# A change to a kernel

A Trainium2 kernel in raw Bass. Each change is traced through the code before it is run; then its result is given, and at the end why.

## The inputs

From the reference program:

~~~python
kernel_name = 'mk_adj_preln_d4_adj_r2_f03cf6'
~~~

The reference program's inputs, by name, type and shape:

~~~text
x: float32 [4096, 128]
adj: float32 [4096, 4096]
L0_gnn_W: float32 [128, 128]
L0_gnn_b: float32 [128]
L1_gnn_W: float32 [128, 128]
L1_gnn_b: float32 [128]
L2_gnn_weight: float32 [128, 128]
L2_gnn_a_l: float32 [128]
L2_gnn_a_r: float32 [128]
L2_gnn_b: float32 [128]
L3_gnn_gat_W: float32 [3, 128, 128]
L3_gnn_gat_a: float32 [3, 256, 1]
L3_gnn_edge_Wih: float32 [384, 128]
L3_gnn_edge_Whh: float32 [384, 128]
L3_gnn_edge_bih: float32 [384]
L3_gnn_edge_bhh: float32 [384]
L3_gnn_node_Wih: float32 [384, 128]
L3_gnn_node_Whh: float32 [384, 128]
L3_gnn_node_bih: float32 [384]
L3_gnn_node_bhh: float32 [384]
~~~

## The kernel

This version passes the check below. Parts that the changes do not touch are left out, as marked.

~~~python
from contextlib import ExitStack
import concourse.bass as bass
from concourse import mybir
from concourse.alu_op_type import AluOpType as ALU
ACT = mybir.ActivationFunctionType
AX = mybir.AxisListType
F32 = mybir.dt.float32
F32R = mybir.dt.float32r
BF16 = mybir.dt.bfloat16
I32 = mybir.dt.int32
P = 128
N = 4096
T = N // P
W = 512
# ... lines 15 to 22 stand in the diff
SLOPE = 0.2
LN2 = 0.6931471805599453
WINDOWS = P // (3 * HEADS)
STEP = 120.0
LIFT = 78.0
VCOLS = 3 * HEADS * WINDOWS
ECOLS = 3 * 2 * HEADS + 1
SCORES = 2 * HEADS
RING_OUT = 4
GROUPS = 4
AHEAD = 2
# ... lines 34 to 41 stand in the diff
PREP_HEAD, PREP_SIGN = 9, 8
SLOW_STEPS = 2 * HEADS
CELL_A, CELL_B = 3, 6
CELL_STEPS = 2 * CELL_B + 1
def at(c, step, off, size):
    if isinstance(c, int):
        return slice(step * c + off, step * c + off + size)
    return bass.ds(c * step + off, size)
class Steps:
    def __init__(self, eng, sem, k, c):
        self.eng, self.sem, self.k, self.base, self.n = eng, sem, k, c * k, 0
    def inc(self, instruction):
        self.n += 1
        instruction.then_inc(self.sem, 1)
    def link(self, instruction):
        self.inc(instruction)
        self.eng.wait_ge(self.sem, self.base + self.n)
    def done(self):
        assert self.n == self.k, (self.sem, self.n)
def over_chunks(eng, body):
    body(0, True)
    with eng.Fori(1, C) as c:
        body(c, False)
def over_chunks_deep(eng, body):
    body(0, False, False)
    body(1, True, False)
    with eng.Fori(2, C) as c:
        body(c, True, True)
def build(nc, x_d, rows_d, cols_d, diag_d, w_d, gru_d, col_d, row_d, out_d):
    with ExitStack() as ctx:
        def sb(name, shape, dt=F32):
            return ctx.enter_context(nc.sbuf_tensor(name, shape, dt))
        def sem(name):
            return ctx.enter_context(nc.semaphore(name))
# ... lines 76 to 78 left out
        bank = [ctx.enter_context(nc.psum_tensor(f"bank{i}", [P, W], F32)) for i in range(8)]
        a_lo = shared("a_lo", [P, G * UNIT], F32R)
        ring = sb("ring", [P, G * UNIT])
        x = sb("x", [P, N])
        s_hi = shared("s_hi", [P, N], F32R)
        reg1 = sb("reg1", [P, N])
        s_lo = shared("s_lo", [P, N], F32R)
# ... lines 86 to 88 left out
        a_hi = shared("a_hi", [P, 8192], F32R)
        work = sb("work", [P, 8192])
        half = sb("half", [P, W])
        outT = sb("outT", [P, W])
        hn = sb("hn", [P, W])
        hT = sb("hT", [P, W])
        wts = sb("wts", [P, 10 * P])
        gru = sb("gru", [P, 4 * 3 * P])
# ... lines 97 to 102 stand in the diff
        b2all = sb("b2all", [P, P])
        wel = sb("wel", [P, P])
        wlr = sb("wlr", [P, 2])
        wa = sb("wa", [P, SCORES])
        gb = sb("gb", [P, 8])
        dinv0 = sb("dinv0", [P, T])
        dinv1 = sb("dinv1", [P, T])
# ... lines 110 to 138 left out
        deg = reg4[:, 1024:1024 + 7 * T]
        def gunit(g):
            b = g % GBUFS
            return work[:, b * UNIT:(b + 1) * UNIT]
# ... lines 143 to 150 left out
        pmask = work[:, 0:UNIT].bitcast(BF16)
        mmask = work[:, UNIT:2 * UNIT].bitcast(BF16)
# ... lines 153 to 164 left out
        spare = ring[:, RING_OUT * UNIT:G * UNIT]
# ... lines 166 to 174 left out
        s_passed = sem("waits_passed")
        s_const, s_xin = sem("constants_loaded"), sem("x_loaded")
        s_rows = [sem(f"row_tile_loaded{i}") for i in range(4)]
        s_unit = [sem(f"unit_loaded{i}") for i in range(G)]
        s_pc, s_dc, s_pw, s_dw = sem("pool_constants"), sem("dve_constants"), sem("weights_made"), sem("weights_kept")
        s_degd, s_dega, s_degs = sem("degree_half_dve"), sem("degree_half_act"), sem("degree_steps")
        s_degr = sem("degree_root")
        NODE = ("deg", "agg0", "agg1", "gat")
        s_ln, s_root, s_hturn, s_hT, s_proj, s_pkeep = (
# ... lines 184 to 190 stand in the diff
        s_ahi, s_alo = ({p: sem(f"{p}_unit_{what}") for p in ("agg0", "agg1")} for what in ("high", "low"))
        PASSES = ("agg0", "agg1", "gat", "edge", "norm", "out")
        s_mm = {p: sem(f"{p}_unit_multiplied") for p in PASSES}
        s_half, s_sum, s_turn = ({p: sem(f"{p}_{what}") for p in PASSES[:5]}
                                 for what in ("half_kept", "sum_kept", "sum_turned"))
        s_cut = {p: sem(f"{p}_turned_kept") for p in ("edge", "norm")}
        s_mask = {p: sem(f"{p}_masks") for p in ("edge", "norm")}
        s_e02, s_hall = sem("gat_exponentials"), sem("gat_hT_stored")
        s_gmax, s_grelu, s_gexp, s_gy = sem("gat_max"), sem("gat_relu"), sem("gat_exp"), sem("gat_weights")
        s_gmm = s_mm["gat"]
        s_gdd, s_gdp, s_gden = sem("gat_den_dve"), sem("gat_den_pool"), sem("gat_den_summed")
        s_fix = {p: sem(f"{p}_diagonal_cleared") for p in ("edge", "norm", "out")}
        s_ee, s_prep, s_ptop, s_vexp = sem("edge_steps"), sem("prep_steps"), sem("prep_top"), sem("prep_exp")
        s_flag = sem("flag_ready")
        s_ne, s_nexp, s_nturn, s_nrow = sem("norm_steps"), sem("norm_exp"), sem("norm_rows_turned"), sem("norm_rows_kept")
        s_clamp, s_exp, s_y, s_used = sem("out_clamped"), sem("out_exp"), sem("out_weights"), sem("out_tile_used")
        s_slow = sem("out_negative_steps")
        s_gg, s_ggk, s_rr, s_rrk = sem("guards_spread"), sem("guards_kept"), sem("dens_spread"), sem("dens_kept")
        s_nk, s_es, s_esk = sem("out_sums_kept"), sem("edge_support"), sem("edge_support_kept")
        s_gm, s_ga, s_gv = sem("gates_multiplied"), sem("gates_tanh"), sem("gates_steps")
        s_ot, s_res, s_store = sem("out_turned"), sem("out_result"), sem("out_stored")
        def hold(eng):
            eng.sem_inc(s_passed, 1)
        def loaded(p, c, g):
            if p == "out":
                return s_unit[g % RING_OUT], c * 32 + (16 * C * 5 + 16 * (g // RING_OUT + 1))
            return s_unit[g], c * 16 + (16 * C * PASSES.index(p) + 16)
        def ring_at(p, g, off=0, size=UNIT):
            slot = g % RING_OUT if p == "out" else g
            return slice(slot * UNIT + off, slot * UNIT + off + size)
        last_reader = {"agg0": s_mm["agg0"], "agg1": s_mm["agg1"], "gat": s_gy,
                       "edge": s_mask["edge"], "norm": s_mask["norm"], "out": s_mm["out"]}
        block = ctx.enter_context(nc.Block())
        @block.sync
        def _(sp):
# ... lines 226 to 229 left out
            for s in range(4):
                sp.dma_start(ring[:, s * N:(s + 1) * N], rows_d[s * P:(s + 1) * P, :]).then_inc(s_rows[s], 16)
            with sp.Fori(1, C) as c:
                for s in range(4):
                    sp.wait_ge(s_degd, c * 4 + (s - 3))
                    sp.wait_ge(s_dega, c * 4 + (s - 3))
                    sp.dma_start(ring[:, s * N:(s + 1) * N], rows_d[at(c, W, s * P, P), :]).then_inc(s_rows[s], 16)
            def load(p, c, g):
                sp.dma_start(ring[:, ring_at(p, g)], cols_d[at(c, G * P, g * P, P), :]).then_inc(loaded(p, 0, g)[0], 16)
            before = None
            for p in PASSES:
                slots = RING_OUT if p == "out" else G
                for g in range(G):
                    if g >= slots:
                        sp.wait_ge(last_reader[p], g - slots + 1)
                    elif before is None:
                        sp.wait_ge(s_degd, T - 3 + g // 2)
                        sp.wait_ge(s_dega, T - 3 + g // 2)
                    else:
                        sp.wait_ge(last_reader[before], G * (C - 1) + g + 1)
                    load(p, 0, g)
                with sp.Fori(1, C) as c:
                    for g in range(G):
                        sp.wait_ge(last_reader[p], c * G + (g - slots + 1))
                        load(p, c, g)
                before = p
        @block.gpsimd
        def _(pool):
            pool.memset(ident[:, :], 0.0).then_inc(s_pc, 1)
            pool.memset(ones[:, :], 1.0).then_inc(s_pc, 1)
            pool.memset(grows[:, N:N + W], 0.0).then_inc(s_pc, 1)
# ... lines 261 to 273 stand in the diff
                for g in range(G):
                    for q in range(1, Q):
                        m = g * Q + q
                        y = gunit(g)[:, q * W:(q + 1) * W]
                        pool.wait_ge(s_gy, c * G + (g + 1))
                        if m == 1:
                            hold(pool)
                            pool.tensor_copy(den_p, y).then_inc(s_gdp, 1)
                        else:
                            pool.wait_ge(s_gdp, c * (T - G) + (g * (Q - 1) + q - 1))
                            pool.tensor_tensor(den_p, den_p, y, ALU.add).then_inc(s_gdp, 1)
            over_chunks(pool, gat_body)
        @block.scalar
        def _(act):
            def root(p, c):
                act.wait_ge(s_ln[p], c * LN_STEPS[p] + LN_ROOT[p])
                act.activation(rstd[:, Q:2 * Q], rstd[:, 0:Q], ACT.Sqrt).then_inc(s_root[p], 1)
            def keep_hT(p, c, first, func):
                act.wait_ge(s_hturn[p], c + 1)
                if not first:
                    act.wait_ge(s_proj[p], c)
                elif p != "deg":
                    act.wait_ge(s_proj[NODE[NODE.index(p) - 1]], C)
                act.activation(hT[:, :], bank[3][:, :], func).then_inc(s_hT[p], 1)
            def keep_half(p, c, first, m=P):
                act.wait_ge(s_mm[p], c * G + G // 2)
                if not first:
                    act.wait_ge(s_sum[p], c)
                elif p != "agg0":
                    act.wait_ge(s_sum[PASSES[PASSES.index(p) - 1]], C)
                act.activation(half[0:m, :], bank[0][0:m, :], ACT.Copy).then_inc(s_half[p], 1)
            def deg_body(c, first):
                for s in range(4):
# ... lines 307 to 309 left out
                    act.activation(work[:, 0:N // 2], ring[:, s * N + N // 2:(s + 1) * N], ACT.Copy,
                                   accum_out=degp[:, at(c, 2 * Q, 2 * s + 1, 1)]).then_inc(s_dega, 1)
                    if s == 0:
                        root("deg", c)
                    if s == 2:
                        keep_hT("deg", c, first, ACT.Relu)
            over_chunks(act, deg_body)
            act.wait_ge(s_degs, 3)
            act.activation(deg[:, 3 * T:5 * T], deg[:, T:3 * T], ACT.Sqrt).then_inc(s_degr, 1)
            def project_keep(p, c):
                act.wait_ge(s_proj[p], c + 1)
                if p == "agg0":
                    act.activation(reg3[:, at(c, W, 0, W)], bank[4][:, :], ACT.Identity,
                                   bias=cols[:, 0:1]).then_inc(s_pkeep[p], 1)
                else:
                    act.activation(reg3[:, at(c, W, 0, W)], bank[4][:, :], ACT.Copy)
                    act.activation(reg4[:, at(c, W, 0, W)], bank[5][:, :], ACT.Copy,
                                   scale=1 - SLOPE).then_inc(s_pkeep_act, 1)
            for p in ("agg0", "agg1"):
                def finish_hT(p, c):
                    act.wait_ge(s_hturn[p], c)
# ... lines 331 to 346 stand in the diff
                        elif g == 0:
# ... lines 348 to 357 stand in the diff
                if p == "agg0":
                    act.wait_ge(s_bn, 2)
                    act.activation(bnmv[:, 3:4], bnmv[:, 2:3], ACT.Sqrt).then_inc(s_bnroot, 1)
            act.wait_ge(s_pkeep["agg1"], C)
            elr_v = elr[:, :].rearrange("p (t h) -> p h t", h=2)
            act.activation(el02[:, :], elr_v[:, 0, :], ACT.Exp, scale=SLOPE).then_inc(s_e02, 1)
            act.activation(er02[:, :], elr_v[:, 1, :], ACT.Copy, scale=SLOPE).then_inc(s_e02, 1)
            act.activation(er08[:, :], elr_v[:, 1, :], ACT.Copy, scale=1 - SLOPE).then_inc(s_e02, 1)
            act.wait_ge(s_pkeep_act, C)
            act.wait_ge(s_e02, 3)
            act.wait_ge(s_mm["agg1"], G * C)
            def store_hT(c):
                act.wait_ge(s_hturn["gat"], c)
                act.wait_ge(s_proj["agg1"], C)
                act.wait_ge(s_proj["gat"], c - 1)
                act.activation(hT[:, :], bank[3][:, :], ACT.Copy).then_inc(s_hT["gat"], 1)
                act.activation(reg2[:, at(c, W, -W, W)], bank[3][:, :], ACT.Copy).then_inc(s_hall, 1)
            def gat_body(c, before, two_before):
                for g in range(G):
                    if before and g == 6:
                        root("gat", c - 1)
                    if two_before and g == 1:
                        store_hT(c - 1)
                    if g >= GBUFS or before:
# ... lines 382 to 384 left out
                    for q in (2, 3):
                        m = g * Q + q
                        act.activation(gunit(g)[:, q * W:(q + 1) * W], reg4[:, at(c, W, 0, W)], ACT.Relu,
# ... lines 388 to 394 left out
                    if g == 6:
                        keep_half("gat", c, not before)
            over_chunks_deep(act, gat_body)
            store_hT(C - 1)
            root("gat", C - 1)
            store_hT(C)
            def cut(p, c):
                act.wait_ge(s_turn[p], c + 1)
                if p == "edge":
                    act.activation(eraw[:, :], bank[2][:, 0:Q * ECOLS], ACT.Copy).then_inc(s_cut[p], 1)
                else:
                    act.activation(vcut, bank[2][:, 0:Q * VCOLS], ACT.Copy).then_inc(s_cut[p], 1)
            def edge_body(c, first):
                if not first:
                    if not isinstance(c, int):
                        act.wait_ge(s_ee, c * EDGE_STEPS - EDGE_STEPS)
                    cut("edge", c - 1)
                keep_half("edge", c, first, ECOLS)
# ... lines 413 to 422 left out
            def guard_rows(c):
                act.wait_ge(s_nturn, c + 1)
                act.activation(grows[:, at(c, W, 0, W)], bank[3][0:SCORES, :], ACT.Copy).then_inc(s_nrow, 1)
            def norm_body(c, first):
# ... lines 427 to 430 left out
                keep_half("norm", c, first, VCOLS)
# ... lines 432 to 440 left out
            def keep_guards(c):
                act.wait_ge(s_gg, c + 1)
                act.wait_ge(s_clamp, c * T)
                for k in range(HEADS):
                    last = act.activation(negg[:, k * W:(k + 1) * W], bank[SPREAD[k]][:, :], ACT.Copy)
                last.then_inc(s_ggk, 1)
            def keep_dens(c, first):
# ... lines 448 to 450 left out
                for k in range(HEADS):
                    last = act.activation(rden[:, k * W:(k + 1) * W], bank[5 + k][:, :], ACT.Copy)
                last.then_inc(s_rrk, 1)
            def keep_edge_support(c):
                act.wait_ge(s_es, c)
                act.wait_ge(s_gm, c * 2 - 2)
                act.activation(esT, bank[4][:, :], ACT.Copy, scale=1.0 / HEADS).then_inc(s_esk, 1)
# ... lines 458 to 466 left out
            def store(c):
                act.wait_ge(s_res, c)
                act.dma_start(out_d.rearrange("(t p) f -> p t f", p=P)[:, at(c, Q, -Q, Q), :],
# ... lines 470 to 501 left out
        def _(dve):
            def spread(ap, n, axis=2):
                shape = [P, ap.shape[1]]
                shape.insert(axis, n)
                return ap.unsqueeze(axis).to_broadcast(shape)
            s = Steps(dve, s_dc, 2, 0)
            for b in range(WINDOWS):
                dve.memset(wconst[:, b:b + 1], STEP * b + LIFT)
# ... lines 510 to 515 stand in the diff
            for cell in range(2):
                bi, bh = 9 + 6 * cell, 12 + 6 * cell
                dve.tensor_tensor(gb[:, 4 * cell:4 * cell + 2], cols[:, bi:bi + 2], cols[:, bh:bh + 2], ALU.add)
                dve.tensor_copy(gb[:, 4 * cell + 2:4 * cell + 3], cols[:, bi + 2:bi + 3])
                last = dve.tensor_copy(gb[:, 4 * cell + 3:4 * cell + 4], cols[:, bh + 2:bh + 3])
            s.link(last)
            s.done()
            gb_v = gb[:, :].rearrange("p (c g) -> p c g", g=4)[:, :, 0:2]
# ... lines 524 to 534 left out
            def norm_in(s, c):
                for q in range(Q):
                    last = dve.bn_stats(stats[:, q * 6:(q + 1) * 6], x[:, at(c, W, q * P, P)])
# ... lines 538 to 542 left out
                s.inc(dve.tensor_scalar(rstd[:, 0:Q], mv[:, 1:2 * Q:2], EPS, None, ALU.add))
            def norm_out(s, p, c, cc):
                dve.wait_ge(s_root[p], cc)
                s.link(dve.reciprocal(rstd[:, 2 * Q:3 * Q], rstd[:, Q:2 * Q]))
                for q in range(Q):
                    last = dve.tensor_scalar(hn[:, q * P:(q + 1) * P], x[:, at(c, W, q * P, P)],
                                             mv[:, 2 * q:2 * q + 1], rstd[:, 2 * Q + q:2 * Q + q + 1],
                                             ALU.subtract, ALU.mult)
                return last
            dve.wait_ge(s_xin, 16)
            def deg_body(c, first):
                s = Steps(dve, s_ln["deg"], LN_STEPS["deg"], c)
                for t in range(4):
                    if t == 0:
                        norm_in(s, c)
                    if t == 1:
                        if not first:
                            dve.wait_ge(s_hturn["deg"], c)
                        s.inc(norm_out(s, "deg", c, c + 1))
                        s.done()
                    dve.wait_ge(s_rows[t], c * 16 + 16)
                    dve.tensor_reduce(degp[:, at(c, 2 * Q, 2 * t, 1)], ring[:, t * N:t * N + N // 2],
                                      AX.X, ALU.add).then_inc(s_degd, 1)
                dve.wait_ge(s_proj["deg"], c + 1)
                dve.tensor_copy(reg3[:, at(c, W, 0, W)], bank[4][:, :]).then_inc(s_pkeep["deg"], 1)
# ... lines 568 to 572 left out
            s.link(dve.tensor_tensor(deg[:, 0:T], degp_v[:, 0, :], degp_v[:, 1, :], ALU.add))
            s.link(dve.tensor_scalar(deg[:, 0:T], deg[:, 0:T], 1.0, None, ALU.add))
            dve.tensor_scalar(deg[:, 2 * T:3 * T], deg[:, 0:T], 1.0e-30, None, ALU.max)
            s.inc(dve.scalar_tensor_tensor(deg[:, T:2 * T], deg[:, 0:T], 0.0, deg[:, 0:T], ALU.is_equal, ALU.add))
            dve.wait_ge(s_degr, 1)
            s.link(dve.reciprocal(deg[:, 5 * T:7 * T], deg[:, 3 * T:5 * T]))
            dve.scalar_tensor_tensor(dinv0[:, :], deg[:, 0:T], 0.0, deg[:, 5 * T:6 * T], ALU.not_equal, ALU.mult)
            s.link(dve.scalar_tensor_tensor(dinv1[:, :], deg[:, 0:T], 0.0, deg[:, 6 * T:7 * T], ALU.is_gt, ALU.mult))
            s.done()
            def scale(p, g):
                s = Steps(dve, s_scale[p], 3, g)
                dinv = (dinv0 if p == "agg0" else dinv1)[:, g * Q:(g + 1) * Q]
                if p == "agg0":
                    src = reg3[:, g * W:(g + 1) * W]
                else:
                    dve.wait_ge(s_bnturn, g + 1)
                    src = bank[2][:, :]
                s.link(dve.tensor_tensor(per_tile(hn[:, :]), per_tile(src), spread(dinv, P), ALU.mult))
                s.link(dve.tensor_copy(s_hi[:, g * W:(g + 1) * W], hn[:, :]))
                s.link(dve.tensor_tensor(s_lo[:, g * W:(g + 1) * W], hn[:, :],
                                        s_hi[:, g * W:(g + 1) * W].bitcast(F32), ALU.subtract))
                s.done()
            def bn_norm(g):
                if g:
                    dve.wait_ge(s_bnturn, g)
                dve.tensor_scalar(outT[:, :], reg3[:, g * W:(g + 1) * W], bnmv[:, 0:1], bnmv[:, 5:6],
                                  ALU.subtract, ALU.mult).then_inc(s_bnnorm, 1)
            def take_sum(p, c, first, m=P):
                dve.wait_ge(s_mm[p], c * G)
                dve.wait_ge(s_half[p], c)
                if first:
                    if p == "agg1":
                        dve.wait_ge(s_bnturn, C)
                else:
                    dve.wait_ge(s_turn[p], c - 1)
                dve.tensor_tensor(outT[0:m, :], bank[1][0:m, :], half[0:m, :], ALU.add).then_inc(s_sum[p], 1)
# ... lines 609 to 620 stand in the diff
            def agg_project(p, c):
                if p == "agg0":
                    dve.wait_ge(s_pkeep[p], c)
                    dve.bn_stats(bnst[:, at(c, 6, -6, 6)], reg3[:, at(c, W, -W, W)]).then_inc(s_bnstat, 1)
                else:
                    dve.wait_ge(s_proj[p], c)
                    dve.tensor_copy(elr[:, at(c, 2 * Q, -2 * Q, 2 * Q)], bank[6][:, 0:2 * Q]).then_inc(s_pkeep[p], 1)
            for p in ("agg0", "agg1"):
                if p == "agg1":
                    s = Steps(dve, s_bn, 4, 0)
                    dve.wait_ge(s_bnstat, C)
                    s.link(dve.bn_aggr(bnmv[:, 0:2], bnst[:, :]))
                    s.inc(dve.tensor_scalar(bnmv[:, 2:3], bnmv[:, 1:2], float(N) / (N - 1), None, ALU.mult))
                    dve.wait_ge(s_bnroot, 1)
                    s.link(dve.tensor_scalar(bnmv[:, 4:5], bnmv[:, 3:4], 1.0e-6, None, ALU.add))
# ... lines 636 to 667 stand in the diff
            dve.wait_ge(s_e02, 3)
            dve.wait_ge(s_pkeep_act, C)
            dve.wait_ge(s_mm["agg1"], G * C)
            spv, smv = (a.rearrange("p (t e) -> p t e", e=ECOLS) for a in (sp_all, sm_all))
            dve.memset(spv[:, :, ECOLS - 1:ECOLS], 0.0)
            dve.memset(smv[:, :, ECOLS - 1:ECOLS], 1.0)
            def gat_nodes_in(c, s):
                e = el02[:, at(c, Q, -Q, Q)]
                dve.wait_ge(s_gden, c)
                dve.wait_ge(s_turn["gat"], c)
# ... lines 678 to 681 left out
                for q in range(Q):
                    xq = x[:, at(c, W, q * P - W, P)]
                    last = dve.scalar_tensor_tensor(xq, bank[2][:, q * P:(q + 1) * P],
                                                    den[:, 3 * Q + q:3 * Q + q + 1], xq, ALU.mult, ALU.add)
                s.link(last)
                xc = per_tile(x[:, at(c, W, -W, W)])
                s.link(dve.tensor_tensor(xc, xc, spread(b2all[:, :], Q, 1), ALU.add))
                norm_in(s, c - 1)
            def gat_nodes_out(c, s):
                dve.wait_ge(s_hturn["gat"], c - 1)
                s.link(norm_out(s, "gat", c - 1, c))
                s.link(dve.tensor_scalar(hn[:, :], hn[:, :], 0.0, None, ALU.max))
                s.inc(dve.tensor_copy(reg1[:, at(c, W, -W, W)], hn[:, :]))
                s.done()
            def gat_project(c):
                s = Steps(dve, s_pkeep["gat"], U_STEPS, c - 1)
# ... lines 698 to 700 left out
                spc, smc = (a[:, at(c, Q * ECOLS, -Q * ECOLS, Q * ECOLS)].rearrange("p (t e) -> p t e", e=ECOLS)
                            for a in (sp_all, sm_all))
                dve.wait_ge(s_proj["gat"], c)
                s.link(dve.tensor_copy(u, bank[4][:, 0:HS]))
                s.link(dve.tensor_copy(spc[:, :, 0:SCORES], uv))
                s.link(dve.tensor_tensor(rv, uv, spc[:, :, 0:SCORES], ALU.subtract))
                s.link(dve.tensor_copy(spc[:, :, SCORES:2 * SCORES], rv))
                s.link(dve.tensor_tensor(uv, rv, spc[:, :, SCORES:2 * SCORES], ALU.subtract))
# ... lines 709 to 715 left out
            def gat_max(c, g, before):
                if g >= GBUFS or before:
# ... lines 718 to 720 left out
                for q in (0, 1):
                    m = g * Q + q
                    last = dve.tensor_scalar(gunit(g)[:, q * W:(q + 1) * W], reg4[:, at(c, W, 0, W)],
                                             elr[:, 2 * m + 1:2 * m + 2], er02[:, m:m + 1], ALU.add, ALU.max)
                last.then_inc(s_gmax, 1)
            def gat_body(c, before, two_before):
                s = Steps(dve, s_ln["gat"], LN_STEPS["gat"], c - 1)
                gat_max(c, 0, before)
                for g in range(G):
                    if g + 1 < G:
                        gat_max(c, g + 1, before)
                    if before and g == 1:
                        take_sum("gat", c, False)
                    dve.wait_ge(*loaded("gat", c, g))
                    dve.wait_ge(s_gexp, c * (3 * G) + 3 * (g + 1))
                    dve.scalar_tensor_tensor(gunit(g), ring[:, ring_at("gat", g)], 0.0, gunit(g),
                                             ALU.not_equal, ALU.mult).then_inc(s_gy, 1)
                    if before and g == 0:
# ... lines 739 to 743 left out
                    else:
                        dve.wait_ge(s_gdd, c * G + g)
                        dve.tensor_tensor(den_v, den_v, y, ALU.add).then_inc(s_gdd, 1)
                    if before and g == 3:
                        gat_nodes_in(c, s)
                    if before and g == 5:
                        gat_nodes_out(c, s)
                    if two_before and g == 2:
                        gat_project(c - 1)
            over_chunks_deep(dve, gat_body)
            gat_project(C - 1)
            take_sum("gat", C, False)
            s = Steps(dve, s_ln["gat"], LN_STEPS["gat"], C - 1)
# ... lines 757 to 759 left out
            def clear_diagonal(p, c, g):
                def clear():
                    for q in range(Q):
                        z = ring[:, ring_at(p, g, q * W + q * P, P)]
# ... lines 764 to 766 left out
                if isinstance(c, int):
# ... lines 768 to 773 left out
            def masks(p, c, g, first):
                dve.wait_ge(*loaded(p, c, g))
                clear_diagonal(p, c, g)
                if g >= 2 or not first:
                    dve.wait_ge(s_mm[p], c * G + (g - 1))
                elif p == "edge":
# ... lines 780 to 782 left out
                src, dst = ring[:, ring_at(p, g)], slice((g % 2) * UNIT, (g % 2 + 1) * UNIT)
                dve.tensor_scalar(pmask[:, dst], src, 0.0, None, ALU.is_gt)
                dve.tensor_scalar(mmask[:, dst], src, 0.0, None, ALU.is_lt).then_inc(s_mask[p], 1)
            def edge_nodes(c):
# ... lines 787 to 790 left out
                s.link(dve.tensor_tensor(es, ev[:, :, 2 * SCORES:3 * SCORES], ev[:, :, SCORES:2 * SCORES], ALU.add))
                s.link(dve.tensor_tensor(es, es, ev[:, :, 0:SCORES], ALU.add))
                ec = e6[:, at(c, Q * SCORES, -Q * SCORES, Q * SCORES)]
                s.link(dve.scalar_tensor_tensor(ec, esum[:, :], SLOPE, esum[:, :], ALU.mult, ALU.max))
                ec = ec.rearrange("p (t e) -> p t e", e=SCORES)
                dec = d_e[:, at(c, Q * HEADS, -Q * HEADS, Q * HEADS)].rearrange("p (t e) -> p t e", e=HEADS)
                dve.tensor_tensor(dec, ec[:, :, HEADS:SCORES], ec[:, :, 0:HEADS], ALU.subtract)
                s.inc(dve.tensor_copy(cnt[:, at(c, Q, -Q, Q)].unsqueeze(2), ev[:, :, ECOLS - 1:ECOLS]))
                s.done()
            def edge_body(c, first):
                for g in range(G):
                    masks("edge", c, g, first)
                    if not first and g == 1:
                        take_sum("edge", c, False, ECOLS)
# ... lines 805 to 807 left out
            take_sum("edge", C, False, ECOLS)
# ... lines 809 to 817 left out
            s.inc(dve.tensor_scalar(top[0:H4, 8:8 + H4], ident[0:H4, 0:H4], top[0:H4, 4:5], None, ALU.mult))
            dve.wait_ge(s_ptop, 2)
            dve.tensor_scalar(flag[0:1, 0:1], bank[3][0:1, HEADS:H4], 0.0, None, ALU.is_gt).then_inc(s_flag, 1)
            s.link(dve.tensor_scalar(top[:, 12:12 + HEADS], bank[3][:, 0:HEADS], ROUND, None, ALU.add))
            s.link(dve.tensor_scalar(c0[:, 0:HEADS], top[:, 12:12 + HEADS], ROUND, 1.0, ALU.subtract, ALU.add))
# ... lines 823 to 828 left out
            dve.wait_ge(s_mm["edge"], G * C)
# ... lines 830 to 903 left out
            def take_chunk(c):
                dve.wait_ge(s_mm["out"], c * G)
# ... lines 906 to 920 left out
            def cell_out_steps(c, cell, s):
                dve.wait_ge(s_ga, c * 4 + (2 * cell - 2))
                s.link(dve.tensor_tensor(gr, reg2[:, at(c, W, -W, W)], gn, ALU.subtract))
                s.link(dve.scalar_tensor_tensor(gr, gz, 1.0, gr, ALU.add, ALU.mult))
                if cell == 0:
                    s.link(dve.scalar_tensor_tensor(cell_out, gr, 0.5, gn, ALU.mult, ALU.add))
                else:
                    dve.wait_ge(s_ot, c - 1)
                    s.link(dve.scalar_tensor_tensor(cells, gr, 0.5, gn, ALU.mult, ALU.add))
                    s.inc(dve.tensor_tensor(cells, cells, cell_out, ALU.add))
                    s.done()
            def result(c):
                dve.wait_ge(s_ot, c)
                dve.wait_ge(s_store, c * 16 - 16)
                for q in range(Q):
                    last = dve.scalar_tensor_tensor(res[:, q * P:(q + 1) * P], bank[5][:, q * P:(q + 1) * P],
                                                    diag[:, at(c, Q, q - Q, 1)], x[:, at(c, W, q * P - W, P)],
                                                    ALU.mult, ALU.add)
                last.then_inc(s_res, 1)
            def exponents(c, t, first, negatives):
# ... lines 941 to 943 left out
                for k in range(HEADS):
                    arg = negg[:, k * W:(k + 1) * W]
                    if negatives:
                        if k == 0:
# ... lines 948 to 950 left out
                            s.link(dve.tensor_scalar(nmask, ring[:, ring_at("out", t // Q, (t % Q) * W, W)],
                                                        0.0, None, ALU.is_lt))
                        s.link(dve.scalar_tensor_tensor(slow, nmask, d_e[:, t * HEADS + k:t * HEADS + k + 1],
                                                           arg, ALU.mult, ALU.add))
                        arg = slow
                    last = dve.tensor_scalar(tiles(t)[:, k * W:(k + 1) * W], arg,
                                             e6[:, t * SCORES + k:t * SCORES + k + 1], 0.0, ALU.add, ALU.min)
# ... lines 958 to 960 left out
            def out_body(c, first, negatives):
# ... lines 962 to 966 left out
                for t in range(T):
# ... lines 968 to 975 left out
                    dve.tensor_tensor(tv, tv, spread(ring[:, ring_at("out", g, q * W, W)], HEADS, 1),
# ... lines 977 to 1001 left out
        def _(pe):
            def turn(dst, src, m=P):
                for q in range(Q):
                    last = pe.transpose(dst[:, q * m:(q + 1) * m], src[0:m, q * P:(q + 1) * P], ident[0:m, 0:m])
# ... lines 1006 to 1014 left out
            def turn_h(p, c):
                pe.wait_ge(s_ln[p], c * LN_STEPS[p])
                if not (isinstance(c, int) and c == 1):
                    pe.wait_ge(s_hT[p], c - 1)
                elif p != "deg":
                    pe.wait_ge(s_hT[NODE[NODE.index(p) - 1]], C)
                if p == "gat":
                    pe.wait_ge(s_hall, c - 1) if not (isinstance(c, int) and c == 1) else None
                turn(bank[3], hn).then_inc(s_hturn[p], 1)
            def project(p, c):
                pe.wait_ge(s_hT[p], c)
                if p == "deg":
                    if not (isinstance(c, int) and c == 1):
# ... lines 1028 to 1032 left out
                elif p == "agg0":
                    pe.wait_ge(s_pkeep["deg"], C)
                    pe.wait_ge(s_pkeep[p], c - 1)
                    last = pe.matmul(bank[4][:, :], w1t, hT[:, :], start=True, stop=True)
                elif p == "agg1":
                    pe.wait_ge(s_pkeep["agg0"], C)
# ... lines 1039 to 1055 left out
            def deg_body(c, first):
                turn_h("deg", c + 1)
                project("deg", c + 1)
            pe.wait_ge(s_ln["deg"], LN_STEPS["deg"])
            turn(bank[3], hn).then_inc(s_hturn["deg"], 1)
            project("deg", 1)
            with pe.Fori(2, C + 1) as c:
                turn_h("deg", c)
                project("deg", c)
            def turn_sum(p, c, m=P):
                pe.wait_ge(s_sum[p], c)
                if p in ("edge", "norm"):
                    if not (isinstance(c, int) and c == 1):
                        pe.wait_ge(s_cut[p], c - 1)
                    else:
                        pe.wait_ge(s_ln["gat"], C * LN_STEPS["gat"])
                else:
                    pe.wait_ge(s_ln[p], (c - 1) * LN_STEPS[p])
                hold(pe)
                turn(bank[2], outT, m).then_inc(s_turn[p], 1)
            def accumulator(p, c, first, g):
# ... lines 1077 to 1092 stand in the diff
                    if g:
                        pe.wait_ge(s_scale["agg1"], 3 * (g - 1) + 1)
# ... lines 1095 to 1116 stand in the diff
                            pe.matmul(acc[:, :], sh, hi, start=begin, stop=False)
# ... lines 1118 to 1130 stand in the diff
                project(p, C)
            pe.wait_ge(s_pkeep_act, C)
            def gat_body(c, before, two_before):
                for g in range(G):
                    acc = accumulator("gat", c, not before, g)
                    pe.wait_ge(s_gy, c * G + (g + 1))
                    for q in range(Q):
                        m = g * Q + q
                        begin, end = limits(g, q)
                        last = pe.matmul(acc[:, :], reg3[:, m * P:(m + 1) * P],
                                         gunit(g)[:, q * W:(q + 1) * W], start=begin, stop=end)
                    last.then_inc(s_gmm, 1)
                    if two_before and g == 1:
                        project("gat", c - 1)
                    if before and g == 1:
                        turn_sum("gat", c)
                    if before and g == 5:
                        turn_h("gat", c)
                pe.wait_ge(s_gdd, c * G + G)
                pe.wait_ge(s_gdp, c * (T - G) + (T - G))
                if before:
                    pe.wait_ge(s_ln["gat"], c * LN_STEPS["gat"])
# ... lines 1153 to 1157 left out
            over_chunks_deep(pe, gat_body)
            project("gat", C - 1)
            turn_sum("gat", C)
            turn_h("gat", C)
            project("gat", C)
            def masked(p, m, plus, minus, extra):
                def body(c, first):
                    for g in range(G):
                        acc = accumulator(p, c, first, g)
                        pe.wait_ge(s_mask[p], c * G + (g + 1))
                        for q in range(Q):
                            t = g * Q + q
                            begin, end = limits(g, q)
                            o = (g % 2) * UNIT + q * W
                            pe.matmul(acc[0:m, :], plus[:, t * m:(t + 1) * m], pmask[:, o:o + W],
                                      start=begin, stop=False)
                            last = pe.matmul(acc[0:m, :], minus[:, t * m:(t + 1) * m], mmask[:, o:o + W],
                                             start=False, stop=end)
                        last.then_inc(s_mm[p], 1)
# ... lines 1177 to 1181 left out
            pe.wait_ge(s_pkeep["gat"], C * U_STEPS)
# ... lines 1183 to 1186 left out
            pe.transpose(bank[2][0:HEADS + 1, 0:P], top[:, 0:HEADS + 1], ident[:, :]).then_inc(s_ptop, 1)
# ... lines 1188 to 1191 left out
            def turn_rows(c):
                pe.wait_ge(s_ne, c * NORM_STEPS)
                if not (isinstance(c, int) and c == 1):
                    pe.wait_ge(s_nrow, c - 1)
                for q in range(Q):
                    last = pe.transpose(bank[3][0:SCORES, q * P:(q + 1) * P],
                                        nr[:, q * SCORES:(q + 1) * SCORES], ident[:, :])
# ... lines 1199 to 1202 left out
            def spread_rows(c, first_row, banks):
                for k in range(HEADS):
                    r = first_row + k
                    last = pe.matmul(bank[banks[k]][:, :], pick[:, r * P:(r + 1) * P], grows[:, at(c, W, 0, W)],
                                     start=True, stop=True)
                return last
            def gates(c, cell, src):
                h = reg2[:, at(c, W, -W, W)]
# ... lines 1211 to 1249 left out
            def out_body(c, first):
                for g in range(G):
                    for q in range(Q):
                        t = g * Q + q
                        begin, end = t == 0, t == T - 1
                        h = reg1[:, t * P:(t + 1) * P]
                        if begin and not first:
                            pe.wait_ge(s_nk, c)
                        for k in range(HEADS):
                            if k == 0:
                                pe.wait_ge(s_y, c * T + (t + 1))
                            last = pe.matmul(bank[1 + k][:, :], h, tiles(t)[:, k * W:(k + 1) * W],
                                             start=begin, stop=end)
                        last.then_inc(s_used, 1)
                        last = pe.matmul(bank[0][:, :], h, ring[:, ring_at("out", g, q * W, W)],
                                         start=begin, stop=end)
                    last.then_inc(s_mm["out"], 1)
# ... lines 1267 to 1322 left out
~~~

## The check

Each version is built for the chip and then run in the instruction-level simulator with its race detector on. The run must end, and the outputs must be finite and agree with the reference within bounds. A version can fail by a data race, a semaphore race, a deadlock, NaN or inf, wrong values, a read of memory that it has not written, or a refusal by the build. The simulator fills memory that was never written with NaN and refuses most reads of bytes that still belong to an earlier tile.

## Change 1, to the kernel above

~~~diff
--- before.py
+++ after.py
@@ -15,8 +15,6 @@
 C = N // W
 Q = W // P
 G = T // Q
-POOL_UNITS = (1, 4, 6)
-DVE_UNITS = tuple(g for g in range(G) if g not in POOL_UNITS)
 UNIT = Q * W
 HEADS = 3
 EPS = 1e-5
@@ -34,8 +32,8 @@
 GBUFS = 3
 WINDOW_MIN = 2.3e-19
 ROUND = 12582912.0
-LN_STEPS = {"deg": 5, "agg0": 8, "agg1": 8, "gat": 13}
-LN_ROOT = {"deg": 3, "agg0": 6, "agg1": 6, "gat": 9}
+LN_STEPS = {"deg": 5, "agg0": 6, "agg1": 6, "gat": 13}
+LN_ROOT = {"deg": 3, "agg0": 4, "agg1": 4, "gat": 9}
 U_STEPS = 7
 EDGE_STEPS = 4
 NORM_STEPS, NORM_EXP = 17, 14
@@ -97,6 +95,7 @@
         cols = sb("cols", [P, 21])
         diag = sb("diag", [P, T])
         ident = sb("ident", [P, P])
+        ident_r = sb("ident_r", [P, P], F32R)
         ones = sb("ones", [P, P])
         offdiag = sb("offdiag", [P, P])
         pick = sb("pick", [SCORES, SCORES * P])
@@ -184,7 +183,6 @@
             {p: sem(f"{p}_{what}") for p in NODE}
             for what in ("norm_steps", "norm_root", "h_turned", "hT_kept", "projected", "projection_kept"))
         s_pkeep_act = sem("agg1_projection_kept_act")
-        s_alo_pool = {p: sem(f"{p}_unit_low_pool") for p in ("agg0", "agg1")}
         s_scale = {p: sem(f"{p}_scale_steps") for p in ("agg0", "agg1")}
         s_bnstat = sem("bn_statistics")
         s_bn, s_bnroot, s_bnnorm, s_bnturn = sem("bn_steps"), sem("bn_root"), sem("bn_normalised"), sem("bn_turned")
@@ -261,13 +259,6 @@
             pool.wait_ge(s_pc, 3)
             pool.affine_select(out=ident[:, :], in_=ident[:, :], compare_op=ALU.not_equal, fill=1.0,
                                base=0, pattern=[[-1, P]], channel_multiplier=1).then_inc(s_pc, 1)
-            for p in ("agg0", "agg1"):
-                with pool.Fori(0, C) as c:
-                    for g in POOL_UNITS:
-                        pool.wait_ge(s_ahi[p], c * G + (g + 1))
-                        pool.tensor_tensor(a_lo[:, ring_at(p, g)], ring[:, ring_at(p, g)],
-                                           a_hi[:, (g % 4) * UNIT:(g % 4 + 1) * UNIT].bitcast(F32),
-                                           ALU.subtract).then_inc(s_alo_pool[p], 1)
             def gat_body(c, first):
                 if not first:
                     pool.wait_ge(s_gden, c)
@@ -331,16 +322,25 @@
                     act.wait_ge(s_proj["deg" if p == "agg0" else "agg0"], C)
                     act.wait_ge(s_proj[p], c - 1)
                     act.activation(hT[:, :], bank[3][:, :], ACT.Relu).then_inc(s_hT[p], 1)
-                def agg_body(c, before, two_before, p=p):
+                def keep_sum(p, c):
+                    act.wait_ge(s_mm[p], c * G)
+                    if c > 1:
+                        act.wait_ge(s_turn[p], c - 1)
+                    elif p == "agg1":
+                        act.wait_ge(s_bnturn, C)
+                    act.activation(outT[:, :], bank[(c - 1) % 2][:, :], ACT.Copy).then_inc(s_sum[p], 1)
+                for c in range(C):
                     for g in range(G):
-                        if before and g == 7:
+                        if c > 1 and g == 1:
+                            finish_hT(p, c - 1)
+                        if c > 1 and g == 4:
+                            project_keep(p, c - 2)
+                        if c > 0 and g == 3:
+                            keep_sum(p, c)
+                        if c > 0 and g == 5:
                             root(p, c - 1)
-                        if two_before and g == 2:
-                            finish_hT(p, c - 1)
-                        if two_before and g == 4:
-                            project_keep(p, c - 2)
                         act.wait_ge(*loaded(p, c, g))
-                        if g >= 4 or before:
+                        if g >= 4 or c:
                             act.wait_ge(s_mm[p], c * G + (g - 3))
                         elif p == "agg1":
                             act.wait_ge(s_mm["agg0"], G * C - 3 + g)
@@ -348,10 +348,9 @@
                             act.wait_ge(s_dega, T)
                         act.activation(a_hi[:, (g % 4) * UNIT:(g % 4 + 1) * UNIT],
                                        ring[:, ring_at(p, g)], ACT.Copy).then_inc(s_ahi[p], 1)
-                    keep_half(p, c, not before)
-                over_chunks_deep(act, agg_body)
                 finish_hT(p, C - 1)
                 project_keep(p, C - 2)
+                keep_sum(p, C)
                 root(p, C - 1)
                 finish_hT(p, C)
                 project_keep(p, C - 1)
@@ -510,6 +509,7 @@
                 dve.memset(wconst[:, WINDOWS + b:WINDOWS + b + 1], float(WINDOWS - b))
             dve.wait_ge(s_pc, 4)
             dve.tensor_scalar(offdiag[:, :], ident[:, :], -1.0, 1.0, ALU.mult, ALU.add)
+            dve.tensor_copy(ident_r[:, :], ident[:, :])
             s.inc(dve.tensor_copy(pick[:, :].rearrange("p (r m) -> p r m", r=SCORES),
                                   ident[0:SCORES, 0:SCORES].unsqueeze(2).to_broadcast([SCORES, SCORES, P])))
             dve.wait_ge(s_const, 16 * 5)
@@ -609,12 +609,9 @@
             def agg_nodes_in(p, c, s):
                 dinv = dinv0 if p == "agg0" else dinv1
                 dve.wait_ge(s_turn[p], c)
-                dve.wait_ge(s_hturn[p], c - 1)
-                s.link(dve.tensor_tensor(hn[:, :], bank[2][:, :], s_hi[:, at(c, W, -W, W)].bitcast(F32), ALU.add))
-                s.link(dve.tensor_tensor(hn[:, :], hn[:, :], s_lo[:, at(c, W, -W, W)].bitcast(F32), ALU.add))
                 for q in range(Q):
                     xq = x[:, at(c, W, q * P - W, P)]
-                    last = dve.scalar_tensor_tensor(xq, hn[:, q * P:(q + 1) * P], dinv[:, at(c, Q, q - Q, 1)],
+                    last = dve.scalar_tensor_tensor(xq, bank[2][:, q * P:(q + 1) * P], dinv[:, at(c, Q, q - Q, 1)],
                                                     xq, ALU.mult, ALU.add)
                 s.link(last)
                 norm_in(s, c - 1)
@@ -636,32 +633,30 @@
                     s.link(dve.reciprocal(bnmv[:, 5:6], bnmv[:, 4:5]))
                     s.done()
                     bn_norm(0)
-                def agg_body(c, before, two_before, p=p):
+                for c in range(C):
                     s = Steps(dve, s_ln[p], LN_STEPS[p], c - 1)
                     for g in range(G):
-                        if not before:
+                        n = c * G + g
+                        if c == 0:
                             if p == "agg1" and g + 1 < G:
                                 bn_norm(g + 1)
                             scale(p, g)
-                        if before and g == 2:
-                            take_sum(p, c, isinstance(c, int) and c == 1)
-                        if before and g == 4:
+                        if c > 0 and g == 4:
                             agg_nodes_in(p, c, s)
-                        if two_before and g == 5:
+                        if c > 1 and g == 5:
                             agg_project(p, c - 1)
-                        if before and g == 7:
+                        if c > 0 and g == 6:
+                            dve.wait_ge(s_hturn[p], c - 1)
                             s.inc(norm_out(s, p, c - 1, c))
                             s.done()
-                        if g in DVE_UNITS:
-                            dve.wait_ge(s_ahi[p], c * G + (g + 1))
-                            dve.tensor_tensor(a_lo[:, ring_at(p, g)], ring[:, ring_at(p, g)],
-                                              a_hi[:, (g % 4) * UNIT:(g % 4 + 1) * UNIT].bitcast(F32),
-                                              ALU.subtract).then_inc(s_alo[p], 1)
-                over_chunks_deep(dve, agg_body)
+                        dve.wait_ge(s_ahi[p], n + 1)
+                        dve.tensor_tensor(a_lo[:, ring_at(p, g)], ring[:, ring_at(p, g)],
+                                          a_hi[:, (g % 4) * UNIT:(g % 4 + 1) * UNIT].bitcast(F32),
+                                          ALU.subtract).then_inc(s_alo[p], 1)
                 agg_project(p, C - 1)
-                take_sum(p, C, False)
                 s = Steps(dve, s_ln[p], LN_STEPS[p], C - 1)
                 agg_nodes_in(p, C, s)
+                dve.wait_ge(s_hturn[p], C - 1)
                 s.inc(norm_out(s, p, C - 1, C))
                 s.done()
                 agg_project(p, C)
@@ -1077,16 +1072,24 @@
                 if g == 0:
                     if not first:
                         pe.wait_ge(s_half[p], c)
-                    elif p != "agg0":
+                    elif p == "gat":
+                        pe.wait_ge(s_sum["agg1"], C - 1)
+                    else:
                         pe.wait_ge(s_half[PASSES[PASSES.index(p) - 1]], C)
                 if g == G // 2:
                     if not first:
                         pe.wait_ge(s_sum[p], c)
-                    elif p != "agg0":
+                    else:
                         pe.wait_ge(s_sum[PASSES[PASSES.index(p) - 1]], C)
                 return bank[g // (G // 2)]
             def limits(g, q):
                 return (g % (G // 2) == 0 and q == 0), (g % (G // 2) == G // 2 - 1 and q == Q - 1)
+            def own_rows(acc, c):
+                for q in range(Q):
+                    t = c * Q + q
+                    o = acc[:, q * P:(q + 1) * P]
+                    pe.matmul(o, s_hi[:, t * P:(t + 1) * P], ident_r[:, :], start=False, stop=False)
+                    pe.matmul(o, s_lo[:, t * P:(t + 1) * P], ident_r[:, :], start=False, stop=False)
             for p in ("agg0", "agg1"):
                 def turn_bn(g):
                     pe.wait_ge(s_bnnorm, g + 1)
@@ -1095,22 +1098,26 @@
                     else:
                         pe.wait_ge(s_ln["agg0"], C * LN_STEPS["agg0"])
                     turn(bank[2], outT).then_inc(s_bnturn, 1)
-                def agg_body(c, before, two_before, p=p):
+                for c in range(C):
+                    acc = bank[c % 2]
                     for g in range(G):
-                        acc = accumulator(p, c, not before, g)
-                        if not before:
+                        if g == 0:
+                            if c > 1:
+                                pe.wait_ge(s_sum[p], c - 1)
+                            elif p == "agg1":
+                                pe.wait_ge(s_sum["agg0"], C - 1 + c)
+                        if c == 0:
                             if p == "agg1" and g == 0:
                                 turn_bn(0)
                             if p == "agg1" and g + 1 < G:
                                 turn_bn(g + 1)
                             pe.wait_ge(s_scale[p], 3 * (g + 1))
-                        if g in DVE_UNITS:
-                            pe.wait_ge(s_alo[p], c * len(DVE_UNITS) + (DVE_UNITS.index(g) + 1))
-                        else:
-                            pe.wait_ge(s_alo_pool[p], c * len(POOL_UNITS) + (POOL_UNITS.index(g) + 1))
+                        pe.wait_ge(s_alo[p], c * G + g + 1)
+                        if c == 0 and g == 7 or c > 0 and g == 2:
+                            own_rows(acc, c)
                         for q in range(Q):
                             t = g * Q + q
-                            begin, end = limits(g, q)
+                            begin, end = t == 0, t == T - 1
                             hi = a_hi[:, (g % 4) * UNIT + q * W:(g % 4) * UNIT + (q + 1) * W]
                             lo = a_lo[:, ring_at(p, g, q * W, W)]
                             sh, sl = s_hi[:, t * P:(t + 1) * P], s_lo[:, t * P:(t + 1) * P]
@@ -1118,13 +1125,12 @@
                             pe.matmul(acc[:, :], sh, lo, start=False, stop=False)
                             last = pe.matmul(acc[:, :], sl, hi, start=False, stop=end)
                         last.then_inc(s_mm[p], 1)
-                        if two_before and g == 0:
+                        if c > 1 and g == 0:
                             project(p, c - 1)
-                        if before and g == 1:
+                        if c > 0 and g == 0:
                             turn_sum(p, c)
-                        if before and g == 6:
+                        if c > 0 and g == 5:
                             turn_h(p, c)
-                over_chunks_deep(pe, agg_body)
                 project(p, C - 1)
                 turn_sum(p, C)
                 turn_h(p, C)
~~~

### Trace

1. Hunks in order.
 - Constants: `POOL_UNITS` and `DVE_UNITS` go. `LN_STEPS` for agg0/agg1 goes 8 to 6, and `LN_ROOT` 6 to 4.
 - SBUF: `ident_r` [128,128] F32R is added, 512 B per partition.
 - Semaphores: `s_alo_pool` goes.
 - Pool: its share of the `a_lo` subtraction goes.
 - ACT: the agg loop is unrolled. `keep_sum` copies bank `(c-1)%2` to `outT` and increments `s_sum`. `keep_half` is no longer used there, and the `finish_hT` and `root` slots move.
 - DVE: `ident_r` is written. `agg_nodes_in` no longer uses `hn`, `s_hi` or `s_lo`. `take_sum` leaves agg, and all `a_lo` units are made on DVE.
 - PE: the first-chunk guards in `accumulator` change. `own_rows` is new, one bank `c%2` is used per chunk, and the turns move.

2. Constants: C=8, Q=4, G=8, T=32, UNIT=2048. Do the step counts match? `deg` has root 3 and total 5, so `norm_in` contributes 3 increments and `norm_out` with its inc contributes 2. The new `agg_nodes_in` makes one link before `norm_in`: 1+3=4 is the root, and +2=6 is the total. Both constants agree and `s.done()` holds.

3. `ident_r`: who writes it before PE reads it? DVE does `dve.tensor_copy(ident_r[:, :], ident[:, :])` after `dve.wait_ge(s_pc, 4)`. PE's first read is `own_rows` at c=0, g=7, after `pe.wait_ge(s_scale[p], 3 * (g + 1))` = 24. Those increments sit on much later DVE instructions in the same queue, which the Trainium skill's VectorE-queue statement calls strict FIFO, with semaphore waits between. The values 0 and 1 are exact in F32R, and the operand is SBUF with 128 columns. The growth of 512 B is small, and the total cannot be formed because allocations are left out.

4. `own_rows` arithmetic. For chunk c and q, lhsT is `s_hi` tile c*4+q, [node, feature], and rhs is the identity. The result is [feature, node] in columns q*128.., the layout of `acc`. The removed code added `s_hi[:, at(c, W, -W, W)]` after the turn with c one higher, which covers the same tiles. Both high and low parts are added once.
 Is the group open? `begin` is `t == 0`, issued at g=0 over all 512 columns, while `own_rows` comes at g=7 (c=0) or g=2 (c>0). The PSUM page says a matmul without the first flag adds where the bit is set, and t=0 set every column. `end` at t=31 comes later. At c=0 tiles 0..3 are already scaled. The sum is right.

5. Bank reuse. At c=2, PE waits `s_sum[p] >= 1`; `keep_sum(p,1)` read bank 0, which is chunk 2's bank. At c=7 the wait is 6; `keep_sum(6)` read bank 1, as needed. For agg1, c=0 waits agg0's sum 7 (bank 0, chunk 6) and c=1 waits 8 (bank 1, chunk 7). For agg0, c=0,1 have no earlier user in the printed lines. For gat, bank 0 waits `C - 1` = 7 (agg1 chunk 6) and bank 1 at g=4 waits `s_sum["agg1"]` 8. While ACT reads one bank PE writes the other, so no collision arises.

6. `outT` and `half`. `keep_sum(p,c)` waits `s_turn` c-1 before overwriting `outT`. For agg1, c=1, it waits `s_bnturn` 8, so the last batch-norm turn has finished. DVE's `bn_norm(0)` writes `outT` after `agg_nodes_in(agg0,8)` waited `s_turn` 8. DVE's gat `take_sum` follows agg1's `s_turn` 8. For gat, `keep_half` waits `s_sum["agg1"]` 8, now incremented by ACT itself. No printed line still waits on `s_half` of agg0 or agg1.

7. Is there a cycle in a middle chunk, c=3?
 - PE g=0 multiplies, incrementing `s_mm` to 25, then `project(2)` waits `s_hT` 2. ACT supplies it at g=1, needing `s_hturn` 2 (PE, chunk 2) and `s_proj` 1.
 - PE `turn_sum(3)` waits `s_sum` 3 and `s_ln` 12. ACT supplies the first at g=3, needing `s_mm` 24 and `s_turn` 2. DVE supplied 12 at chunk 2, g=6.
 - ACT g=4 does `project_keep(p,1)` on `s_proj` 2, giving the agg0 keep count 2. `a_hi` of unit 4 needs `s_mm` 25, incremented before `project`.
 - DVE g=4 waits `s_turn` 3. DVE g=5 `agg_project(2)` wants keep 2 for agg0 or `s_proj` 2 for agg1; both are available.
 - ACT g=5 `root` waits 2*6+4=16, reached by DVE at g=4. DVE g=6 waits `s_hturn` 2 and `s_root` 3.
 - PE g=5 `turn_h(3)` waits `s_ln` 18, given by DVE at g=6 without needing PE g=6.
 All are available, so the chunk advances.

8. First trips. At c=0 neither `turn_sum` nor `turn_h` runs. ACT units 4..7 wait `s_mm` 1..4, and DVE makes each `a_lo` after `s_ahi` n+1. For agg1 the `bn_norm`/`turn_bn`/`scale` interleave is unchanged. At c=1 there is no `project`. `turn_sum(1)` writes bank 2 after PE passed `s_scale` 24, so `scale` is done with bank 2. `turn_h(1)` waits the previous node's hT 8.

9. Last trip. ACT: `finish_hT(7)`, `project_keep(6)`, `keep_sum(8)` on `s_mm` 64, `root(7)`, `finish_hT(8)`, `project_keep(7)`. PE: `project(7)`, `turn_sum(8)`, `turn_h(8)`, `project(8)`. DVE: `agg_project(7)`, `agg_nodes_in(8)`, `norm_out`, `agg_project(8)`. The extra PE waits in `project("agg1")` are left out; its keep counts are 7 from both engines by then, the same counts as before.

10. `hn` and bank 2. The wait `s_hturn[p]` c-1 was removed from `agg_nodes_in`; does anything write `hn` unguarded? Its only writer there is now `norm_out`, preceded at both places by `dve.wait_ge(s_hturn[p], c - 1)`. Bank 2 is read by DVE at g=4 and rewritten only after `s_ln` of that chunk. `rstd` keeps the `s_ln`/`s_root` handshake.

11. Removed Pool work. `s_alo` counts c*8+g+1, one DVE increment per unit, one writer. ACT reuses an `a_hi` slot after `s_mm` for unit n-4; PE had waited `s_alo` for that unit, so DVE's read is done too. SP reloads a ring unit after its `s_mm`, so `a_lo` readers are done, whether or not it shares bytes with `ring`.

12. Later overwrites of `s_hi`/`s_lo` storage, if shared with `reg1`/`reg2`: `own_rows` reads precede agg1's `s_mm` 64, which both ACT and DVE wait before gat. The single 32-tile fp32 sum in place of two halves changes only rounding.

13. Weighing: no fault was met. The riskiest new accesses are the alternating banks, closed by `pe.wait_ge(s_sum[p], c - 1)` and the agg1/gat guards, and `own_rows`, closed by the `t == 0` start before it. Remaining doubt lies in the left-out lines and the space total. The forecast is a pass.

Verdict before the run: it passes the check (chance of passing: 87 in 100).

### Result

The version passed the check. It also gave the right result on a Trainium2 chip.

## Why change 1 passed

A near version deadlocked:

~~~text
DeadlockException: Deadlock detected!
simulate(): machine quiescent with 5 timeline(s) still parked — deadlock:
  The program has branches, so an instruction said to be still to come may never run.
  Core 0: PE is stuck at I-9589 (EventSemaphore, just before kernel.py:1144): agg1_half_kept (Sem166) is 0 and must be >= 8. Nothing found on this core adds to it.
  Core 0: ACT is stuck at I-1649 (EventSemaphore, just before kernel.py:386): gat_unit_multiplied (Sem161) is 0 and must be >= 1. PE I-9593 (Matmult, kernel.py:1144) would add 1, but comes 4 instructions after I-9589, where PE is stuck; 23 more instructions would add to it.
[cut]
~~~

From that version to this one:

~~~diff
--- before.py
+++ after.py
@@ -1073,10 +1073,12 @@
                     if not first:
                         pe.wait_ge(s_half[p], c)
-                    elif p != "agg0":
+                    elif p == "gat":
+                        pe.wait_ge(s_sum["agg1"], C - 1)
+                    else:
                         pe.wait_ge(s_half[PASSES[PASSES.index(p) - 1]], C)
                 if g == G // 2:
                     if not first:
                         pe.wait_ge(s_sum[p], c)
-                    elif p != "agg0":
+                    else:
                         pe.wait_ge(s_sum[PASSES[PASSES.index(p) - 1]], C)
                 return bank[g // (G // 2)]
~~~

The change takes `keep_half(p, c, not before)` out of the agg loop on ACT. That call held the only printed increment of `s_half["agg0"]` and `s_half["agg1"]`, so any wait left on them with a positive count can never be met. One such wait sits in `accumulator`, which gat still calls.

The near version kept `elif p != "agg0":` with `pe.wait_ge(s_half[PASSES[PASSES.index(p) - 1]], C)`. For gat at g=0 of its first chunk this is `s_half["agg1"] >= 8`. The message shows exactly that: PE is stuck, `agg1_half_kept` is 0, must be >= 8, and nothing found on the core adds to it. ACT then waits for `gat_unit_multiplied`, which PE never reaches.

This version waits `pe.wait_ge(s_sum["agg1"], C - 1)`. ACT's `keep_sum` raises that semaphore to 8. Count 7 means `keep_sum(p, 7)` has read bank (7-1)%2 = 0, the bank gat opens first. Bank 1 is guarded at g=4 by `s_sum["agg1"]` >= 8. Edge and norm still wait on the gat and edge halves, which `keep_half` still produces.

The deciding rule comes from the code and the message: a wait needs an increment that some engine still issues. In the passing kernel before the change, `keep_half` supplied it eight times per pass.

The trace in hindsight. The forecast was right. Steps 5 and 6 decided it: the gat waits of 7 and 8 on `s_sum["agg1"]`, and the finding that no printed line still waits on the agg halves, which is the near version's fault.

Step 10 is false where it says of `hn` "Its only writer there is now `norm_out`": `scale` also writes `hn` in that loop when c is 0. For agg1 its wait on `s_bnturn` puts it behind agg0's last `turn_h`.

Step 9 rested on left-out lines of `project`. The result settles that these do not deadlock and that the build found space. The chip run also gave the right result.

To carry over. When a change removes the producer of a semaphore from some passes, look for every wait on it, including waits in a shared helper that index the previous pass. Check that the replacement semaphore's count covers the same bank.
